# A change to a kernel

A Trainium2 kernel in Tile for eight cores. Each change is traced through the code before it is run; then its result is given, and at the end why.

## The inputs

From the reference program:

~~~python
kernel_name = 'mk_sandwich_d1_jaxref_r8_e17496'
~~~

The reference program's inputs, by name, type and shape, before any split over the cores:

~~~text
L0_attn_x: bfloat16 [8, 256, 128]
L0_attn_w_in: bfloat16 [384, 128]
L0_attn_b_in: bfloat16 [384]
L0_attn_w_out: bfloat16 [128, 128]
L0_attn_b_out: bfloat16 [128]
L0_ffn_centroid: bfloat16 [8, 128]
L0_ffn_Wg: bfloat16 [8, 128, 342]
L0_ffn_bg: bfloat16 [8, 342]
L0_ffn_W1: bfloat16 [8, 128, 342]
L0_ffn_b1: bfloat16 [8, 342]
L0_ffn_W2: bfloat16 [8, 342, 128]
L0_ffn_b2: bfloat16 [8, 128]
~~~

## The kernel

This version passes the check below.

~~~python
import concourse.bass as bass
from concourse import mybir
from concourse.masks import make_identity
F32 = mybir.dt.float32
BF16 = mybir.dt.bfloat16
ALU = mybir.AluOpType
ACT = mybir.ActivationFunctionType
B, L, D = 8, 256, 128
NE, H = 8, 342
NC3, HC = 3, 114
EPS = 1e-5
FILL_A, FILL_B = 12, 2
DVE_ACC = ((3, 1), (5, 1))
def input_shard_spec():
    return {"L0_attn_x": (("core_a", "core_b", "hbm"), None, None)}
def kernel(tc, ins, outs):
    nc = tc.nc
    out = outs[0]
    with (
        tc.sbuf_pool(name="const", bufs=1) as cp,
        tc.sbuf_pool(name="work", bufs=2) as wp,
        tc.psum_pool(name="pgu", bufs=6) as pgu,
        tc.psum_pool(name="py", bufs=2) as py,
    ):
        mine = cp.tile([128, 2, D], BF16, name="mine")
        every = cp.tile([128, B, 2 * D], BF16, name="every")
        with tc.manual_schedule():
            compute(tc, ins, cp, wp, pgu, py, mine)
        with tc.collective(replica_groups=[list(range(8))], shared_outs=[every[:]], sems=1) as coll:
            (recv,) = coll.sems
            coll.remote_dma_broadcast_einops(every[:], mine[:].rearrange("p j d -> p (j d)"), remote_sem=recv, repeat="R p f -> S p R f")
            coll.wait_inc(recv, 16, acquire=[every[:]])
        nc.sync.dma_start(out=out[:, :, :].rearrange("b (p j) d -> p b (j d)", j=2), in_=every[:])
def compute(tc, ins, cp, wp, pgu, py, mine):
    nc = tc.nc
    x_d = ins["L0_attn_x"]
    w_in, b_in = ins["L0_attn_w_in"], ins["L0_attn_b_in"]
    w_out, b_out = ins["L0_attn_w_out"], ins["L0_attn_b_out"]
    cen_d = ins["L0_ffn_centroid"]
    wg_d, bg_d = ins["L0_ffn_Wg"], ins["L0_ffn_bg"]
    w1_d, b1_d = ins["L0_ffn_W1"], ins["L0_ffn_b1"]
    w2_d, b2_d = ins["L0_ffn_W2"], ins["L0_ffn_b2"]
    V, S, P, G = nc.vector, nc.scalar, nc.tensor, nc.gpsimd
    RNG = range(2)
    def const(shape, dt, name):
        return cp.tile(shape, dt, name=name)
    x = const([128, 2, D], BF16, "x")
    wo = const([128, D], BF16, "wo")
    wv = const([128, D], BF16, "wv")
    bv = const([128, 1], BF16, "bv")
    bo = const([128, 1], BF16, "bo")
    wv_src = w_in[:, :].rearrange("(h s) i -> h s i", s=24)
    nc.sync.dma_start(out=x[:], in_=x_d[0].rearrange("(p j) d -> p j d", j=2))
    nc.sync.dma_start(out=wo[:], in_=w_out[:, :])
    nc.sync.dma_start(out=wv[:], in_=wv_src[:, 16:24, :])
    nc.sync.dma_start(out=bv[:], in_=b_in[:].rearrange("(h s) -> h s", s=24)[:, 16:24])
    nc.sync.dma_start(out=bo[:], in_=b_out[:].rearrange("(p o) -> p o", o=1))
    wg = const([128, NE, H], BF16, "wg")
    w1 = const([128, NE, H], BF16, "w1")
    w2 = const([HC + 1, NE, NC3, D], BF16, "w2")
    for e in range(0, NE, 2):
        nc.sync.dma_start(out=wg[:, e:e + 2, :], in_=wg_d[e:e + 2].rearrange("e d h -> d e h"))
        nc.sync.dma_start(out=w1[:, e:e + 2, :], in_=w1_d[e:e + 2].rearrange("e d h -> d e h"))
        nc.sync.dma_start(out=w2[:HC, e:e + 2], in_=w2_d[e:e + 2].rearrange("e (p c) d -> p e c d", c=NC3))
    idf = const([128, 128], F32, "idf")
    make_identity(nc, idf[:])
    cen = const([NE, D], BF16, "cen")
    bgn = const([NE, H], BF16, "bgn")
    b1n = const([NE, H], BF16, "b1n")
    G.dma_start(out=bgn[:], in_=bg_d[:, :])
    G.dma_start(out=b1n[:], in_=b1_d[:, :])
    G.dma_start(out=cen[:], in_=cen_d[:, :])
    G.dma_start(out=w2[HC:HC + 1, :, 0, :], in_=b2_d[:, :].rearrange("(o e) d -> o e d", o=1))
    iota_i = const([128, NE], mybir.dt.int32, "iota_i")
    G.iota(iota_i[:], [[1, NE]], base=0, channel_multiplier=0)
    half = const([128, 4], F32, "half")
    G.memset(half[:], 0.5)
    quart = const([128, 128], F32, "quart")
    G.memset(quart[:], 0.25)
    iota_f = const([128, NE], F32, "iota_f")
    G.tensor_copy(iota_f[:], iota_i[:])
    junk = const([128, 512], BF16, "junk")
    V.memset(junk[:], 0.0)
    eps = const([128, 1], F32, "eps")
    V.memset(eps[:], EPS)
    warm = const([128, 1], F32, "warm")
    S.activation(warm[:], eps[:], ACT.Sqrt)
    hb = [[const([HC + (c == 0), 2, D], BF16, f"hb{i}{c}") for c in range(NC3)] for i in RNG]
    for i in RNG:
        V.memset(hb[i][0][96:HC + 1], 1.0)
    cb = const([128, 128], BF16, "cb")
    V.tensor_scalar(cb[:], idf[:], 1.0 / D, None, ALU.subtract)
    idb = const([128, 128], BF16, "idb")
    V.tensor_copy(idb[:], idf[:])
    def bank():
        return pgu.tile([128, 512], F32, name="gu")
    p1, pq, pb, pz0, pz1, wps = [bank()[:, :D] for _ in range(5)] + [bank()]
    pz = [pz0, pz1]
    def fill(n, cols):
        for _ in range(n):
            P.matmul(wps[:, :cols], junk[:, :128], junk[:, :cols], start=True, stop=True)
    fill(4, 512)
    pxt = py.tile([128, 3, D], BF16, name="ye")
    xt = const([128, 2, D], BF16, "xt")
    xst = const([128, 2, 6], F32, "xst")
    mv1 = const([128, 2, 2], F32, "mv1")
    sd1 = const([128, 2], F32, "sd1")
    r1 = const([128, 2], F32, "r1")
    xc = const([128, 2, D], F32, "xc")
    for j in RNG:
        P.transpose(pxt[:, j, :], x[:, j, :], idb[:])
    for j in RNG:
        V.bn_stats(xst[:, j, :], x[:, j, :])
    P.matmul(p1, wo[:], cb[:], start=True, stop=True)
    p1h = const([128, D], BF16, "p1h")
    p1l = const([128, D], BF16, "p1l")
    S.copy(xt[:], pxt[:, 0:2, :])
    S.copy(p1h[:], p1)
    for j in RNG:
        V.bn_aggr(mv1[:, j, :], xst[:, j, :])
    V.tensor_tensor(p1l[:], p1, p1h[:], ALU.subtract)
    wsum = const([128, 1], F32, "wsum")
    wjunk = const([128, D], F32, "wjunk")
    S.activation(wjunk[:], wv[:], ACT.Copy, accum_out=wsum[:])
    S.activation(sd1[:], mv1[:, :, 1], ACT.Sqrt, bias=eps[:, 0:1])
    mh = const([128, 1], BF16, "mh")
    ml = const([128, 1], BF16, "ml")
    V.tensor_scalar(mh[:], wsum[:], -1.0 / D, None, ALU.mult)
    V.scalar_tensor_tensor(ml[:], wsum[:], -1.0 / D, mh[:], ALU.mult, ALU.subtract)
    def bcast(col):
        return col[:, 0:1].to_broadcast([128, 128])
    P.matmul(pq, wv[:], p1h[:], start=True, stop=False)
    P.matmul(pq, wv[:], p1l[:], start=False, stop=False)
    P.matmul(pq, bcast(mh), p1h[:], start=False, stop=False)
    P.matmul(pq, bcast(mh), p1l[:], start=False, stop=False)
    P.matmul(pq, bcast(ml), p1h[:], start=False, stop=True)
    V.reciprocal(r1[:], sd1[:])
    V.tensor_scalar(xc[:, 0, :], x[:, 0, :], mv1[:, 0, 0:1], None, ALU.subtract)
    qh = const([128, D], BF16, "qh")
    ql = const([128, D], BF16, "ql")
    S.copy(qh[:], pq)
    V.tensor_tensor(ql[:], pq, qh[:], ALU.subtract)
    P.matmul(pb, bcast(bv), p1h[:], start=True, stop=False)
    P.matmul(pb, bcast(bv), p1l[:], start=False, stop=False)
    P.matmul(pb, bcast(bo), cb[:], start=False, stop=True)
    bc = const([128, D], F32, "bc")
    S.copy(bc[:], pb)
    for j in RNG:
        P.matmul(pz[j], xt[:, j, :], qh[:], start=True, stop=False)
    for j in RNG:
        P.matmul(pz[j], xt[:, j, :], ql[:], start=False, stop=True)
    V.tensor_scalar(xc[:, 1, :], x[:, 1, :], mv1[:, 1, 0:1], None, ALU.subtract)
    y = const([128, 2, D], F32, "y")
    sq = const([128, 2, D], F32, "sq")
    v2 = const([128, 2], F32, "v2")
    e3 = const([128, 2], F32, "e3")
    sd2 = const([128, 2], F32, "sd2")
    r2 = const([128, 2], F32, "r2")
    x1 = const([128, 2, D], F32, "x1")
    w = const([128, 2, D], F32, "w")
    v3 = const([128, 2], F32, "v3")
    sd3 = const([128, 2], F32, "sd3")
    r3 = const([128, 2], F32, "r3")
    st = const([128, 2, 6], F32, "st")
    mv = const([128, 2, 2], F32, "mv")
    xs = const([128, 2, D], BF16, "xs")
    xl = const([128, 2, D], BF16, "xl")
    xsT = const([128, 2, D], BF16, "xsT")
    xlT = const([128, 2, D], BF16, "xlT")
    ct = const([128, NE], BF16, "ct")
    csq = const([128, NE], F32, "csq")
    bp = const([HC, 2, NC3, NE], F32, "bp")
    fill(FILL_A - 6, 256)
    P.transpose(pxt[:, 2, :NE], cen[:], idb[:NE, :NE])
    for k, bn in enumerate((bgn, b1n)):
        for c in range(NC3):
            o = NE * (1 + k * NC3 + c)
            P.transpose(pxt[:HC, 2, o:o + NE], bn[:, c::NC3], idb[:NE, :NE])
    fill(5, 256)
    for j in RNG:
        V.scalar_tensor_tensor(y[:, j, :], pz[j], r1[:, j:j + 1], bc[:], ALU.mult, ALU.add)
    S.activation(sq[:, 0, :], y[:, 0, :], ACT.Square, scale=D ** -0.5, accum_out=v2[:, 0:1])
    S.activation(sd2[:, 0:1], v2[:, 0:1], ACT.Sqrt, bias=eps[:, 0:1])
    V.bn_stats(st[:, 0, :], y[:, 1, :])
    V.bn_aggr(mv[:, 0, :], st[:, 0, :])
    S.activation(sd2[:, 1:2], mv[:, 0, 1:2], ACT.Sqrt, bias=eps[:, 0:1])
    V.scalar_tensor_tensor(w[:, 0, :], xc[:, 0, :], sd2[:, 0:1], y[:, 0, :], ALU.mult, ALU.add)
    V.tensor_scalar(e3[:, 0:1], v2[:, 0:1], EPS, EPS, ALU.add, ALU.mult)
    V.tensor_scalar(e3[:, 1:2], mv[:, 0, 1:2], EPS, EPS, ALU.add, ALU.mult)
    V.scalar_tensor_tensor(w[:, 1, :], xc[:, 1, :], sd2[:, 1:2], y[:, 1, :], ALU.mult, ALU.add)
    S.activation(sq[:, 0, :], w[:, 0, :], ACT.Square, scale=D ** -0.5, accum_out=v3[:, 0:1])
    S.activation(sd3[:, 0:1], v3[:, 0:1], ACT.Sqrt, bias=e3[:, 0:1])
    V.bn_stats(st[:, 1, :], w[:, 1, :])
    V.tensor_copy(bp[:].rearrange("p k c e -> p (k c e)"), pxt[:HC, 2, NE:7 * NE])
    V.bn_aggr(mv[:, 1, :], st[:, 1, :])
    S.activation(sd3[:, 1:2], mv[:, 1, 1:2], ACT.Sqrt, bias=e3[:, 1:2])
    tl = const([128, 1], F32, "tl")
    S.activation(tl[:], sd3[:, 1:2], ACT.Silu)
    pxs = py.tile([128, 4, D], BF16, name="ye")
    V.tensor_scalar(ct[:], pxt[:, 2, :NE], -2.0, None, ALU.mult)
    V.reciprocal(r2[:], sd2[:])
    for j in RNG:
        V.reciprocal(r3[:, j:j + 1], sd3[:, j:j + 1])
        V.tensor_scalar(xs[:, j, :], w[:, j, :], r3[:, j:j + 1], None, ALU.mult)
    P.transpose(pxs[:, 0, :], xs[:, 0, :], idb[:])
    fill(FILL_B, 128)
    P.transpose(pxs[:, 1, :], xs[:, 1, :], idb[:])
    fill(FILL_B, 128)
    V.tensor_copy(xsT[:], pxs[:, 0:2, :])
    for j in RNG:
        V.scalar_tensor_tensor(xl[:, j, :], w[:, j, :], r3[:, j:j + 1], xs[:, j, :], ALU.mult, ALU.subtract)
    rr = const([128, 2], F32, "rr")
    s2 = const([128, 2], F32, "s2")
    G.tensor_copy(v3[:, 1:2], mv[:, 1, 1:2])
    G.tensor_tensor(rr[:], r3[:], r3[:], ALU.mult)
    G.tensor_tensor(s2[:], v3[:], rr[:], ALU.mult)
    G.tensor_scalar(s2[:], s2[:], float(D), None, ALU.mult)
    G.tensor_tensor(csq[:], ct[:], ct[:], ALU.mult)
    for j in RNG:
        G.tensor_scalar(x1[:, j, :], w[:, j, :], r2[:, j:j + 1], mv1[:, j, 0:1], ALU.mult, ALU.add)
    xsTf = xsT[:].rearrange("p a b -> p (a b)")
    def gate_up(e):
        banks = [bank()[:HC] for _ in range(NC3)]
        for c in range(NC3):
            P.matmul(banks[c][:, :256], wg[:, e, c::NC3], xsTf, start=True, stop=True)
            P.matmul(banks[c][:, 256:], w1[:, e, c::NC3], xsTf, start=True, stop=True)
        return banks
    def glu(e, banks, between=None):
        hs = []
        for c in range(NC3):
            s = wp.tile([HC, 256], BF16, name=f"s{c}")
            S.activation(s[:], banks[c][:, :256], ACT.Silu, bias=bp[:, 0, c, e:e + 1])
            h = hb[e % 2][c]
            V.scalar_tensor_tensor(h[:HC].rearrange("p a b -> p (a b)"), banks[c][:, 256:], bp[:, 1, c, e:e + 1], s[:],
                                   ALU.add, ALU.mult)
            hs.append(h)
            if between:
                between(c)
        return hs
    def down(e, hs):
        ye = py.tile([128, 2, D], F32, name="ye")
        for j in RNG:
            for c in range(NC3):
                P.matmul(ye[:, j, :], hs[c][:, j, :], w2[:HC + (c == 0), e, c, :], start=(c == 0), stop=(c == NC3 - 1))
        return ye
    we = const([128, 2, NE], F32, "we")
    acc = [const([128, D], F32, f"acc{j}") for j in RNG]
    def gather(e, ye):
        for j in RNG:
            if e == NE - 1 or (e, j) in DVE_ACC:
                V.scalar_tensor_tensor(acc[j][:], ye[:, j, :], we[:, j, e:e + 1], acc[j][:], ALU.mult, ALU.add)
            elif e == 0:
                S.activation(acc[j][:], ye[:, j, :], ACT.Copy, scale=we[:, j, e:e + 1])
            else:
                t = wp.tile([128, D], F32, name=f"t{j}")
                S.activation(t[:], ye[:, j, :], ACT.Copy, scale=we[:, j, e:e + 1])
                G.tensor_tensor(acc[j][:], acc[j][:], t[:], ALU.add)
    g0 = gate_up(0)
    for j in RNG:
        P.transpose(pxs[:, 2 + j, :], xl[:, j, :], idb[:])
    V.tensor_copy(xlT[:], pxs[:, 2:4, :])
    prt = py.tile([128, 512], F32, name="ye")
    for j in RNG:
        pj = prt[:, 8 * j:8 * j + 8]
        P.matmul(pj, xsT[:, j, :], ct[:], start=True, stop=False)
        P.matmul(pj, quart[:], csq[:], start=False, stop=False)
        P.matmul(pj, xlT[:, j, :], ct[:], start=False, stop=True)
    g1 = gate_up(1)
    d2 = const([128, 2, NE], F32, "d2")
    top = const([128, 2, 8], F32, "top")
    idx = const([128, 2, 8], mybir.dt.uint32, "idx")
    idxf = const([128, 2, 2], F32, "idxf")
    dist = const([128, 2, 2], F32, "dist")
    df = const([128, 2], F32, "df")
    th = const([128, 2], F32, "th")
    w0 = const([128, 2], F32, "w0")
    msk = const([128, 2, 2, NE], F32, "msk")
    S16 = [128, 2, NE]
    def route_a(c):
        if c == 0:
            for j in RNG:
                V.tensor_scalar(d2[:, j, :], prt[:, j * 8:j * 8 + 8], s2[:, j:j + 1], 1e-12, ALU.add, ALU.max)
            for j in RNG:
                V.max(top[:, j, :], d2[:, j, :])
            for j in RNG:
                V.max_index(idx[:, j, :], top[:, j, :], d2[:, j, :])
            G.tensor_tensor(dist[:], top[:, :, 0:2], half[:].rearrange("p (a b) -> p a b", a=2), ALU.pow)
            G.tensor_tensor(df[:], dist[:, :, 0], dist[:, :, 1], ALU.subtract)
        elif c == 1:
            V.tensor_copy(idxf[:], idx[:, :, 0:2])
        else:
            for k in RNG:
                V.tensor_tensor(msk[:, k], iota_f[:].unsqueeze(1).to_broadcast(S16), idxf[:, :, k:k + 1].to_broadcast(S16), ALU.is_equal)
    def route_b(c):
        if c == 0:
            V.tensor_tensor(msk[:, 0], msk[:, 0], msk[:, 1], ALU.subtract)
            V.tensor_scalar(w0[:], th[:], 0.5, 0.5, ALU.mult, ALU.add)
        elif c == 1:
            V.tensor_tensor(we[:], msk[:, 0], w0[:].unsqueeze(2).to_broadcast(S16), ALU.mult)
        else:
            V.tensor_tensor(we[:], we[:], msk[:, 1], ALU.add)
    hs = glu(0, g0, route_a)
    ye_prev = None
    for e in range(NE):
        ye = down(e, hs)
        if e + 2 < NE:
            g2 = gate_up(e + 2)
        if e == 1:
            S.activation(th[:], df[:], ACT.Tanh, scale=0.5)
        if e + 1 < NE:
            hs = glu(e + 1, g1, route_b if e == 1 else None)
        g1 = g2
        if e > 0:
            gather(e - 1, ye_prev)
        ye_prev = ye
    tl2 = const([128, 1], F32, "tl2")
    S.activation(tl2[:], eps[:], ACT.Sqrt)
    gather(NE - 1, ye_prev)
    fst = const([128, 2, 6], F32, "fst")
    mv4 = const([128, 2, 2], F32, "mv4")
    sd4 = const([128, 2], F32, "sd4")
    r4 = const([128, 2], F32, "r4")
    ac = const([128, 2, D], F32, "ac")
    for j in RNG:
        V.bn_stats(fst[:, j, :], acc[j][:])
    for j in RNG:
        V.bn_aggr(mv4[:, j, :], fst[:, j, :])
        S.activation(sd4[:, j:j + 1], mv4[:, j, 1:2], ACT.Sqrt, bias=eps[:, 0:1])
    for j in RNG:
        V.tensor_scalar(ac[:, j, :], acc[j][:], mv4[:, j, 0:1], None, ALU.subtract)
    for j in RNG:
        V.reciprocal(r4[:, j:j + 1], sd4[:, j:j + 1])
    for j in RNG:
        V.scalar_tensor_tensor(mine[:, j, :], ac[:, j, :], r4[:, j:j + 1], x1[:, j, :], ALU.mult, ALU.add)
~~~

## The check

Each version is built for the chip and then run in the instruction-level simulator with its race detector on. The run must end, and the outputs must be finite and agree with the reference within bounds. A version can fail by a data race, a semaphore race, a deadlock, NaN or inf, wrong values, a read of memory that it has not written, or a refusal by the build. The simulator fills memory that was never written with NaN and refuses most reads of bytes that still belong to an earlier tile. Tile gives a tile its slot at its first write; tiles of one tag take their slots in the order in which the code first writes them, while other ready work may be reordered; a deadlock over slots is found when the kernel is built.

## Change 1, to the kernel above

~~~diff
--- before.py
+++ after.py
@@ -10,7 +10,7 @@
 NC3, HC = 3, 114
 EPS = 1e-5
 FILL_A, FILL_B = 12, 2
-DVE_ACC = ((3, 1), (5, 1))
+DVE_ACC = ((2, 1), (3, 1), (5, 1), (6, 1))
 def input_shard_spec():
     return {"L0_attn_x": (("core_a", "core_b", "hbm"), None, None)}
 def kernel(tc, ins, outs):
@@ -50,9 +50,9 @@
     bv = const([128, 1], BF16, "bv")
     bo = const([128, 1], BF16, "bo")
     wv_src = w_in[:, :].rearrange("(h s) i -> h s i", s=24)
-    nc.sync.dma_start(out=x[:], in_=x_d[0].rearrange("(p j) d -> p j d", j=2))
     nc.sync.dma_start(out=wo[:], in_=w_out[:, :])
     nc.sync.dma_start(out=wv[:], in_=wv_src[:, 16:24, :])
+    nc.sync.dma_start(out=x[:], in_=x_d[0].rearrange("(p j) d -> p j d", j=2))
     nc.sync.dma_start(out=bv[:], in_=b_in[:].rearrange("(h s) -> h s", s=24)[:, 16:24])
     nc.sync.dma_start(out=bo[:], in_=b_out[:].rearrange("(p o) -> p o", o=1))
     wg = const([128, NE, H], BF16, "wg")
@@ -94,12 +94,22 @@
     V.tensor_copy(idb[:], idf[:])
     def bank():
         return pgu.tile([128, 512], F32, name="gu")
-    p1, pq, pb, pz0, pz1, wps = [bank()[:, :D] for _ in range(5)] + [bank()]
+    banks0 = [bank() for _ in range(6)]
+    p1, pq, pb, pz0, pz1 = [t[:, :D] for t in banks0[:5]]
+    wps = banks0[5]
     pz = [pz0, pz1]
     def fill(n, cols):
         for _ in range(n):
             P.matmul(wps[:, :cols], junk[:, :128], junk[:, :cols], start=True, stop=True)
     fill(4, 512)
+    P.matmul(p1, wo[:], cb[:], start=True, stop=True)
+    p1h = const([128, D], BF16, "p1h")
+    p1l = const([128, D], BF16, "p1l")
+    S.copy(p1h[:], p1)
+    wsum = const([128, 1], F32, "wsum")
+    wjunk = const([128, D], F32, "wjunk")
+    S.activation(wjunk[:], wv[:], ACT.Copy, accum_out=wsum[:])
+    V.tensor_tensor(p1l[:], p1, p1h[:], ALU.subtract)
     pxt = py.tile([128, 3, D], BF16, name="ye")
     xt = const([128, 2, D], BF16, "xt")
     xst = const([128, 2, 6], F32, "xst")
@@ -107,39 +117,31 @@
     sd1 = const([128, 2], F32, "sd1")
     r1 = const([128, 2], F32, "r1")
     xc = const([128, 2, D], F32, "xc")
-    for j in RNG:
-        P.transpose(pxt[:, j, :], x[:, j, :], idb[:])
-    for j in RNG:
-        V.bn_stats(xst[:, j, :], x[:, j, :])
-    P.matmul(p1, wo[:], cb[:], start=True, stop=True)
-    p1h = const([128, D], BF16, "p1h")
-    p1l = const([128, D], BF16, "p1l")
-    S.copy(xt[:], pxt[:, 0:2, :])
-    S.copy(p1h[:], p1)
-    for j in RNG:
-        V.bn_aggr(mv1[:, j, :], xst[:, j, :])
-    V.tensor_tensor(p1l[:], p1, p1h[:], ALU.subtract)
-    wsum = const([128, 1], F32, "wsum")
-    wjunk = const([128, D], F32, "wjunk")
-    S.activation(wjunk[:], wv[:], ACT.Copy, accum_out=wsum[:])
-    S.activation(sd1[:], mv1[:, :, 1], ACT.Sqrt, bias=eps[:, 0:1])
     mh = const([128, 1], BF16, "mh")
     ml = const([128, 1], BF16, "ml")
     V.tensor_scalar(mh[:], wsum[:], -1.0 / D, None, ALU.mult)
+    V.bn_stats(xst[:, 0, :], x[:, 0, :])
     V.scalar_tensor_tensor(ml[:], wsum[:], -1.0 / D, mh[:], ALU.mult, ALU.subtract)
+    V.bn_stats(xst[:, 1, :], x[:, 1, :])
+    for j in RNG:
+        V.bn_aggr(mv1[:, j, :], xst[:, j, :])
     def bcast(col):
         return col[:, 0:1].to_broadcast([128, 128])
     P.matmul(pq, wv[:], p1h[:], start=True, stop=False)
+    for j in RNG:
+        P.transpose(pxt[:, j, :], x[:, j, :], idb[:])
+    S.copy(xt[:], pxt[:, 0:2, :])
     P.matmul(pq, wv[:], p1l[:], start=False, stop=False)
     P.matmul(pq, bcast(mh), p1h[:], start=False, stop=False)
     P.matmul(pq, bcast(mh), p1l[:], start=False, stop=False)
     P.matmul(pq, bcast(ml), p1h[:], start=False, stop=True)
-    V.reciprocal(r1[:], sd1[:])
-    V.tensor_scalar(xc[:, 0, :], x[:, 0, :], mv1[:, 0, 0:1], None, ALU.subtract)
     qh = const([128, D], BF16, "qh")
     ql = const([128, D], BF16, "ql")
     S.copy(qh[:], pq)
+    S.activation(sd1[:], mv1[:, :, 1], ACT.Sqrt, bias=eps[:, 0:1])
     V.tensor_tensor(ql[:], pq, qh[:], ALU.subtract)
+    V.reciprocal(r1[:], sd1[:])
+    V.tensor_scalar(xc[:, 0, :], x[:, 0, :], mv1[:, 0, 0:1], None, ALU.subtract)
     P.matmul(pb, bcast(bv), p1h[:], start=True, stop=False)
     P.matmul(pb, bcast(bv), p1l[:], start=False, stop=False)
     P.matmul(pb, bcast(bo), cb[:], start=False, stop=True)
@@ -164,12 +166,19 @@
     st = const([128, 2, 6], F32, "st")
     mv = const([128, 2, 2], F32, "mv")
     xs = const([128, 2, D], BF16, "xs")
-    xl = const([128, 2, D], BF16, "xl")
+    wh = const([128, 2, D], BF16, "wh")
+    wl = const([128, 2, D], BF16, "wl")
     xsT = const([128, 2, D], BF16, "xsT")
-    xlT = const([128, 2, D], BF16, "xlT")
+    wT = const([128, 4, D], BF16, "wT")
     ct = const([128, NE], BF16, "ct")
     csq = const([128, NE], F32, "csq")
     bp = const([HC, 2, NC3, NE], F32, "bp")
+    rr = const([128, 2], F32, "rr")
+    s2 = const([128, 2], F32, "s2")
+    pw = banks0[0][:, :256].bitcast(BF16)
+    prt = banks0[1][:, :16]
+    pc2 = banks0[2][:, :NE]
+    c2b = const([128, NE], F32, "c2b")
     fill(FILL_A - 6, 256)
     P.transpose(pxt[:, 2, :NE], cen[:], idb[:NE, :NE])
     for k, bn in enumerate((bgn, b1n)):
@@ -190,34 +199,37 @@
     V.scalar_tensor_tensor(w[:, 1, :], xc[:, 1, :], sd2[:, 1:2], y[:, 1, :], ALU.mult, ALU.add)
     S.activation(sq[:, 0, :], w[:, 0, :], ACT.Square, scale=D ** -0.5, accum_out=v3[:, 0:1])
     S.activation(sd3[:, 0:1], v3[:, 0:1], ACT.Sqrt, bias=e3[:, 0:1])
+    for j in RNG:
+        G.tensor_copy(wh[:, j, :], w[:, j, :])
+        G.tensor_tensor(wl[:, j, :], w[:, j, :], wh[:, j, :], ALU.subtract)
     V.bn_stats(st[:, 1, :], w[:, 1, :])
-    V.tensor_copy(bp[:].rearrange("p k c e -> p (k c e)"), pxt[:HC, 2, NE:7 * NE])
+    V.reciprocal(r3[:, 0:1], sd3[:, 0:1])
     V.bn_aggr(mv[:, 1, :], st[:, 1, :])
+    V.tensor_scalar(xs[:, 0, :], w[:, 0, :], r3[:, 0:1], None, ALU.mult)
     S.activation(sd3[:, 1:2], mv[:, 1, 1:2], ACT.Sqrt, bias=e3[:, 1:2])
     tl = const([128, 1], F32, "tl")
     S.activation(tl[:], sd3[:, 1:2], ACT.Silu)
-    pxs = py.tile([128, 4, D], BF16, name="ye")
     V.tensor_scalar(ct[:], pxt[:, 2, :NE], -2.0, None, ALU.mult)
+    V.tensor_tensor(csq[:], ct[:], ct[:], ALU.mult)
+    V.reciprocal(r3[:, 1:2], sd3[:, 1:2])
+    V.tensor_scalar(xs[:, 1, :], w[:, 1, :], r3[:, 1:2], None, ALU.mult)
+    V.tensor_copy(bp[:].rearrange("p k c e -> p (k c e)"), pxt[:HC, 2, NE:7 * NE])
+    pxs = py.tile([128, 2, D], BF16, name="ye")
+    for j in RNG:
+        P.transpose(pxs[:, j, :], xs[:, j, :], idb[:])
+        P.transpose(pw[:, 2 * j * D:(2 * j + 1) * D], wh[:, j, :], idb[:])
+        fill(FILL_B, 128)
+    for j in RNG:
+        P.transpose(pw[:, (2 * j + 1) * D:(2 * j + 2) * D], wl[:, j, :], idb[:])
+    P.matmul(pc2, quart[:], csq[:], start=True, stop=True)
+    V.tensor_copy(xsT[:], pxs[:])
+    V.tensor_copy(wT[:].rearrange("p a b -> p (a b)"), pw)
+    V.tensor_copy(c2b[:], pc2)
     V.reciprocal(r2[:], sd2[:])
-    for j in RNG:
-        V.reciprocal(r3[:, j:j + 1], sd3[:, j:j + 1])
-        V.tensor_scalar(xs[:, j, :], w[:, j, :], r3[:, j:j + 1], None, ALU.mult)
-    P.transpose(pxs[:, 0, :], xs[:, 0, :], idb[:])
-    fill(FILL_B, 128)
-    P.transpose(pxs[:, 1, :], xs[:, 1, :], idb[:])
-    fill(FILL_B, 128)
-    V.tensor_copy(xsT[:], pxs[:, 0:2, :])
-    for j in RNG:
-        V.scalar_tensor_tensor(xl[:, j, :], w[:, j, :], r3[:, j:j + 1], xs[:, j, :], ALU.mult, ALU.subtract)
-    rr = const([128, 2], F32, "rr")
-    s2 = const([128, 2], F32, "s2")
     G.tensor_copy(v3[:, 1:2], mv[:, 1, 1:2])
     G.tensor_tensor(rr[:], r3[:], r3[:], ALU.mult)
     G.tensor_tensor(s2[:], v3[:], rr[:], ALU.mult)
     G.tensor_scalar(s2[:], s2[:], float(D), None, ALU.mult)
-    G.tensor_tensor(csq[:], ct[:], ct[:], ALU.mult)
-    for j in RNG:
-        G.tensor_scalar(x1[:, j, :], w[:, j, :], r2[:, j:j + 1], mv1[:, j, 0:1], ALU.mult, ALU.add)
     xsTf = xsT[:].rearrange("p a b -> p (a b)")
     def gate_up(e):
         banks = [bank()[:HC] for _ in range(NC3)]
@@ -229,6 +241,8 @@
         hs = []
         for c in range(NC3):
             s = wp.tile([HC, 256], BF16, name=f"s{c}")
+            if e == 1 and c == 1:
+                S.activation(th[:], df[:], ACT.Tanh, scale=0.5)
             S.activation(s[:], banks[c][:, :256], ACT.Silu, bias=bp[:, 0, c, e:e + 1])
             h = hb[e % 2][c]
             V.scalar_tensor_tensor(h[:HC].rearrange("p a b -> p (a b)"), banks[c][:, 256:], bp[:, 1, c, e:e + 1], s[:],
@@ -257,16 +271,11 @@
                 G.tensor_tensor(acc[j][:], acc[j][:], t[:], ALU.add)
     g0 = gate_up(0)
     for j in RNG:
-        P.transpose(pxs[:, 2 + j, :], xl[:, j, :], idb[:])
-    V.tensor_copy(xlT[:], pxs[:, 2:4, :])
-    prt = py.tile([128, 512], F32, name="ye")
-    for j in RNG:
-        pj = prt[:, 8 * j:8 * j + 8]
-        P.matmul(pj, xsT[:, j, :], ct[:], start=True, stop=False)
-        P.matmul(pj, quart[:], csq[:], start=False, stop=False)
-        P.matmul(pj, xlT[:, j, :], ct[:], start=False, stop=True)
+        P.matmul(prt[:, 8 * j:8 * j + 8], wT[:, 2 * j, :], ct[:], start=True, stop=False)
+        P.matmul(prt[:, 8 * j:8 * j + 8], wT[:, 2 * j + 1, :], ct[:], start=False, stop=True)
     g1 = gate_up(1)
-    d2 = const([128, 2, NE], F32, "d2")
+    S16 = [128, 2, NE]
+    d2 = const(S16, F32, "d2")
     top = const([128, 2, 8], F32, "top")
     idx = const([128, 2, 8], mybir.dt.uint32, "idx")
     idxf = const([128, 2, 2], F32, "idxf")
@@ -275,29 +284,31 @@
     th = const([128, 2], F32, "th")
     w0 = const([128, 2], F32, "w0")
     msk = const([128, 2, 2, NE], F32, "msk")
-    S16 = [128, 2, NE]
+    for j in RNG:
+        V.scalar_tensor_tensor(d2[:, j, :], prt[:, 8 * j:8 * j + 8], r3[:, j:j + 1], c2b[:], ALU.mult, ALU.add)
+    for j in RNG:
+        V.tensor_scalar(d2[:, j, :], d2[:, j, :], s2[:, j:j + 1], 1e-12, ALU.add, ALU.max)
+    for j in RNG:
+        V.max(top[:, j, :], d2[:, j, :])
+    G.tensor_tensor(dist[:], top[:, :, 0:2], half[:].rearrange("p (a b) -> p a b", a=2), ALU.pow)
+    G.tensor_tensor(df[:], dist[:, :, 0], dist[:, :, 1], ALU.subtract)
+    for j in RNG:
+        G.tensor_scalar(x1[:, j, :], w[:, j, :], r2[:, j:j + 1], mv1[:, j, 0:1], ALU.mult, ALU.add)
     def route_a(c):
         if c == 0:
             for j in RNG:
-                V.tensor_scalar(d2[:, j, :], prt[:, j * 8:j * 8 + 8], s2[:, j:j + 1], 1e-12, ALU.add, ALU.max)
-            for j in RNG:
-                V.max(top[:, j, :], d2[:, j, :])
-            for j in RNG:
                 V.max_index(idx[:, j, :], top[:, j, :], d2[:, j, :])
-            G.tensor_tensor(dist[:], top[:, :, 0:2], half[:].rearrange("p (a b) -> p a b", a=2), ALU.pow)
-            G.tensor_tensor(df[:], dist[:, :, 0], dist[:, :, 1], ALU.subtract)
+            V.tensor_copy(idxf[:], idx[:, :, 0:2])
         elif c == 1:
-            V.tensor_copy(idxf[:], idx[:, :, 0:2])
-        else:
             for k in RNG:
                 V.tensor_tensor(msk[:, k], iota_f[:].unsqueeze(1).to_broadcast(S16), idxf[:, :, k:k + 1].to_broadcast(S16), ALU.is_equal)
+        else:
+            V.tensor_tensor(msk[:, 0], msk[:, 0], msk[:, 1], ALU.subtract)
     def route_b(c):
         if c == 0:
-            V.tensor_tensor(msk[:, 0], msk[:, 0], msk[:, 1], ALU.subtract)
             V.tensor_scalar(w0[:], th[:], 0.5, 0.5, ALU.mult, ALU.add)
         elif c == 1:
             V.tensor_tensor(we[:], msk[:, 0], w0[:].unsqueeze(2).to_broadcast(S16), ALU.mult)
-        else:
             V.tensor_tensor(we[:], we[:], msk[:, 1], ALU.add)
     hs = glu(0, g0, route_a)
     ye_prev = None
@@ -305,10 +316,8 @@
         ye = down(e, hs)
         if e + 2 < NE:
             g2 = gate_up(e + 2)
-        if e == 1:
-            S.activation(th[:], df[:], ACT.Tanh, scale=0.5)
         if e + 1 < NE:
-            hs = glu(e + 1, g1, route_b if e == 1 else None)
+            hs = glu(e + 1, g1, route_b if e == 0 else None)
         g1 = g2
         if e > 0:
             gather(e - 1, ye_prev)
~~~

### Trace

1. Hunks, in the diff's order.
   - `DVE_ACC` gains (2,1) and (6,1), so two more `gather` steps run on the vector engine.
   - The load of `x` moves behind `wo` and `wv` on the sync queue.
   - `banks0` names the six "gu" PSUM tiles. `p1, pq, pb, pz0, pz1` are 128-column slices of tiles 0 to 4, and `wps` is tile 5.
   - `p1`, `p1h`, `p1l` and `wsum` move ahead of the transposes of `x`. `bn_stats`, `sd1` and `r1` move later.
   - `wh`, `wl` and `wT` replace `xl` and `xlT`. `pw`, `prt`, `pc2` reuse banks 0, 1, 2, and `c2b` is new.
   - The xs, r3, ct, csq and bp section is reordered. `pxs` shrinks to [128,2,D].
   - `glu` gains the tanh into `th` at `e == 1 and c == 1`.
   - The `prt` matmuls become two per j. The `d2`, `top`, `dist`, `df` work leaves `route_a`, and x1 moves after it.
   - `route_a` and `route_b` are repartitioned over c.
   - The loop loses its tanh, and `route_b` is passed when `e == 0`.

2. DVE_ACC. At (2,1), does `acc[1]` exist? `gather(0)` writes it by `S.activation(acc[j][:], ...)`, and `gather(1)` adds t on G. The vector update then reads and writes the same `acc[1]`, a tracked dependence. The operands are one PSUM tensor (`ye`) and one SBUF tensor, which is legal for the vector engine.

3. Front section. `S.copy(p1h[:], p1)` follows `P.matmul(p1, ...)`, and `mh` follows the `accum_out=wsum[:]` line. The two transposes of `x` sit between `P.matmul(pq, ..., start=True)` and the next pq matmul. Could they disturb that open group? They write `pxt`, a "ye" tile in another bank, and the PSUM page of the Trainium skill limits the clear to the bank that is written. `sd1` is written by S before `V.reciprocal(r1[:], sd1[:])`, and `mv1` before `xc`. Every read here has an earlier write.

4. Reused banks. `banks0[0][:, :256].bitcast(BF16)` gives 512 bf16 columns, 1024 bytes of a 2048-byte bank. For j=0, `wh` goes to columns 0–127 and `wl` to 128–255; for j=1, to 256–383 and 384–511. All 512 are written before `V.tensor_copy(wT..., pw)`, and transpose input and output are both bf16. The old readers of p1 (`p1h`, `p1l`) come earlier in the code. `pc2` overwrites `pb` after `S.copy(bc[:], pb)`. `prt` overwrites `pq` after `qh` and `ql` are read.

5. Does the second `start=True` in `prt` damage j=0? Per j the order is wh with start, then wl with stop. The j=0 group is complete when j=1 clears the bank's bits; data is kept, so columns 0–7 stand.

6. Slots of "gu", six in all. `gate_up(0)` needs three while `banks0[1]` still awaits `prt`. The tiles with earlier last reads are 0 (wT copy), 2 (`c2b`), 3 and 4 (`y`), and 5 (last fill): five slots. With allocation from the free pool, gate_up(0) takes three of them and gate_up(1) takes two. Its third can wait for the `d2` reads of `prt`, whose matmuls precede gate_up(1) on the tensor queue. No circle follows under a free pool; whether manual scheduling keeps that rule is not printed, so no fault is claimed.

7. Routing arithmetic. `ct = -2c`, so 0.25·sum(ct²) = |c|². `prt` is w·ct, and `prt * r3 + c2b`, then `+ s2`, gives |x|² − 2x·c + |c|². Here `s2 = v3 * r3² * 128` is written on G before its read on V. `wh` is written on G before `wl` reads it, and `w[:, 1, :]` is written above both. The values agree in form with the earlier version, apart from rounding.

8. `route_a` in `glu(0, g0, route_a)`:
   - c=0 writes `idx`, then `idxf`.
   - c=1 reads `idxf` and writes `msk[:,0]` and `msk[:,1]`.
   - c=2 subtracts them.

   `d2` and `top` are written before glu(0). This chain closes.

9. `th`, `w0` and `we`: who writes `th` before `V.tensor_scalar(w0[:], th[:], 0.5, 0.5, ...)`? The old loop ran `S.activation(th[:], df[:], ACT.Tanh, scale=0.5)` before calling `glu(2, g1, route_b)`. That line is removed. The only remaining writer is inside `glu`, under `if e == 1 and c == 1:`.

10. First trip of the main loop, e=0: `down(0)`, `gate_up(2)`, then `glu(1, g1, route_b)`.
   - glu(0) ran earlier with its e = 0, so the condition was false and `th` was not written there.
   - Inside glu(1), c=0: the condition is false. The Silu writes `s`, the vector op writes `h`, then `between(0)` calls `route_b(0)`, which issues `V.tensor_scalar(w0[:], th[:], ...)`. `th` has no writer yet.
   - c=1: only now does S issue the tanh into `th`. Then `between(1)` computes `we` from `w0`.
   - c=2: `route_b(2)` does nothing.

   No later call recomputes `w0`, since trips e = 1 to 7 pass `None` or skip glu.

11. Can dependency tracking put the tanh first? Dependencies follow the traced order. The read of `th` comes first, so the later tanh is an access that must come after it, not a producer for it. S and V are separate queues, and no earlier write exists to wait for. `th` is a `const` tile with no memset, load or copy elsewhere: its uses are the declaration, this read and that tanh. The read therefore meets bytes nothing has written.

12. Consequence if execution went on: `w0` would be NaN, then `we = msk * w0` NaN, then every `acc`. That is downstream of the unwritten read. Tile gives a tile its slot at first write, so the read also precedes placement; either way the first fault is the same read.

13. Tail. `x1` is written on G from `w`, `r2` and `mv1`, all earlier, and read only in the last `V.scalar_tensor_tensor(mine...)`. The broadcast and its wait are untouched.

14. Weighing: the slot question of step 6 is only possible and has a reading that closes it. The read of `th` in `route_b(0)`, one trip of c ahead of its only write, is certain on every schedule. The forecast is failure by a read of never-written memory, with NaN as its downstream symptom.

Verdict before the run: it reads memory that it has not written, or goes out of bounds (chance of passing: 3 in 100).

### Result

The version read memory that it had not written, or went out of bounds.

~~~text
concourse.bass_interp.WorkerFailure: Worker process crashed during simulation: 1 (exit code 1), 2 (exit code 1), 3 (exit code 1), 4 (exit code 1), 5 (exit code 1), 6 (exit code 1), 7 (exit code 1), 8 (exit code 1)
Worker 1 raised RuntimeError: Attempt to read data for sbuf tensor th_353 (id: 84) accessed memory that's uninitialized
(The other workers' errors are in this exception's `raised`, and on stderr.)
~~~

## Trying a fix

Steps 10 and 11 found this fault: `th_353` in the message is the tile `th`, read by `route_b(0)` before its only write. The tanh has to precede `between(0)` in `glu(1)`; testing `c == 0` does that and keeps it inside `glu`.

~~~diff
--- before.py
+++ after.py
@@ -242,5 +242,5 @@
         for c in range(NC3):
             s = wp.tile([HC, 256], BF16, name=f"s{c}")
-            if e == 1 and c == 1:
+            if e == 1 and c == 0:
                 S.activation(th[:], df[:], ACT.Tanh, scale=0.5)
             S.activation(s[:], banks[c][:, :256], ACT.Silu, bias=bp[:, 0, c, e:e + 1])
~~~

The tanh now comes before `route_b(0)` in code order, so `w0` waits for it. Its input `df` is written before `glu(0)`, so no circle arises. The build already settled the slots, and no tile is added. What remains is a fault hidden behind the first read, such as values beyond the bounds after the new split into `wh` and `wl`; recounting the routing sum shows none. Chance of passing: 92 in 100.

The patched version passed the check.

The pass confirms that the read was the only fault the check finds; the version was not run on a chip. The patch cures it: `w0` now waits for the tanh. It gives up the change's place for the tanh behind the c=0 Silu, which now queues behind it. "The tanh has to precede `between(0)`" overstates: `route_b` could instead take `w0` at c=1 and `we` at c=2, leaving the guard alone.

## Why change 1 failed

The deciding rule, that a vector-engine read of bytes nothing has written is refused, as this read of `th` was, comes from the check and the message; the order comes from the code, since dependencies follow the traced order and here the read is traced before the write. Before the change, the loop issued the tanh at `e == 1` ahead of `glu(2, g1, route_b)`.

A chip would be harmed too (not run): `w0` would rest on leftover bytes of `th`, and so would the expert weights in `we`.

The trace in hindsight. The forecast was right, by the right cause. Steps 9 to 11 decided it, and they hold against the code.

Step 6 left the "gu" slots open because the allocator's rule is not printed. The failing version was already built and reached the simulator, and the patched version keeps the same six tiles and the same order of `gate_up` calls, so that doubt is closed. The reuse of banks 0 to 2, the two-matmul `prt` groups and the rewritten distance arithmetic stand unchanged in the patched version, so its pass supports steps 4, 5 and 7, in the simulator only. Step 12's NaN chain was not run.

To carry over. When a producer moves under a loop-index guard and its consumer is a callback keyed on the same index, write out the calls trip by trip and check that the consumer's first trip does not precede the guarded write.
